# Four graph-network layers over 6250 nodes and 200000 edges

A Trainium2 kernel in raw Bass, and a series of changes to it. Each change is traced through the code, then its result is given.

Edges are handled in 196 groups of 1024, and nodes in 49 blocks of 128; each group has a table entry that gives the first and end block of its range, and an engine loops over those blocks as pairs of a group and a block. In layer 0, Pool gathers source rows into four slots, the scalar engine builds `away` and the one-hot `onehot_th`, the vector engine keeps a running maximum per node, and the tensor engine looks up per-edge values into PSUM bank 4. The group's weighted rows are summed one group later: the vector engine writes half one-hots, the tensor engine multiplies them with the rows into banks 2 and 3, and the vector engine adds the result into `A` with a rescale for the changed maximum. Semaphores compared with per-engine pair counters order the look stage (`s_away`, `s_ot`, `s_q`, `s_look`, `s_away_free`) and the sum stage (`half_ready`, `half_done`). Semaphores counted per group (`s_ee`, `s_num`, `s_w_`, `s_scaled`) join the two stages.

## The inputs

The reference program's inputs, by name, type and shape:

~~~text
x: float32 [6250, 128]
src: int32 [200000]
dst: int32 [200000]
edge_attr_64: float32 [200000, 64]
edge_type_40: int32 [200000]
edge_weight: float32 [200000]
L0_gnn_W: float32 [128, 128]
L0_gnn_attn_w: float32 [1, 256]
L0_gnn_rel_emb: float32 [40, 1]
L0_gnn_bias_w: float32 [128]
L1_gnn_W_l: float32 [128, 128]
L1_gnn_W_r: float32 [128, 128]
L2_gnn_W_rel1: float32 [128, 128]
L2_gnn_b_rel1: float32 [128]
L2_gnn_W_root1: float32 [128, 128]
L2_gnn_W_rel2: float32 [128, 128]
L2_gnn_b_rel2: float32 [128]
L2_gnn_W_root2: float32 [128, 128]
L2_gnn_W_rel3: float32 [128, 128]
L2_gnn_b_rel3: float32 [128]
L2_gnn_W_root3: float32 [128, 128]
L3_gnn_W1: float32 [64, 128]
L3_gnn_b1: float32 [128]
L3_gnn_W2: float32 [128, 128]
L3_gnn_b2: float32 [128]
L3_gnn_Wl: float32 [128, 128]
L3_gnn_bl: float32 [128]
~~~

## The kernel

This version passes the check below. Parts that the changes do not touch are left out, as marked.

~~~python
from contextlib import ExitStack
import concourse.bass as bass
import concourse.mybir as mybir
from concourse.alu_op_type import AluOpType as ALU
P = 128
F = 128
N_NODES = 6250
N_EDGES = 200000
N_RELS = 40
N_RBF = 64
NB = -(-N_NODES // P)
NP_ = NB * P
TILES = 8
GE = TILES * P
NG = -(-N_EDGES // GE)
EP = NG * GE
SLOTS = 4
TURNS = NG // SLOTS
PAD_NODE = NP_ - 1
assert NG % SLOTS == 0 and TURNS == NB and PAD_NODE >= N_NODES
HG = NG // 2
ZW = F + 4
S_SRC, S_DST, S_PARTS = F, F + 1, 2 * (F + 2)
PARTS = 4
MW = F + 1
HUGE = 3.0e38
TINY = 1.0e-30
EPS = 1.0e-5
SLOPE = 0.01
C_IDENT, C_TRI, C_ONES, C_NODE, C_GROUP = 0, P, 2 * P, 3 * P, 3 * P + NB
C_SPREAD = C_GROUP + 2
C_WIDTH = C_SPREAD + GE
FAR = 2.0 ** 51
# ... lines 34 to 37 left out
AX = mybir.AxisListType.X
ACT = mybir.ActivationFunctionType
def build_program(nc, T, out):
    ctx = ExitStack()
    with ctx:
        def sb(name, shape, dt=f32):
            return ctx.enter_context(nc.sbuf_tensor(name, shape, dt))
        live = []
        def sem(name):
            live.append(nc.alloc_semaphore(name=name))
            return live[-1]
# ... lines 49 to 51 left out
                def _(e):
                    nc.clear_and_free_semaphores(list(live))
                    e.drain()
            live.clear()
        def dram(name, shape, dt=f32):
            return nc.dram_tensor(name, shape, dt, kind="Internal").ap()
# ... lines 58 to 69 left out
        W = {n: sb("w_" + n, [P, F + 2 if n == "L0_gnn_Wt" else F]) for n in names}
# ... lines 71 to 81 left out
        X = sb("X", [P, NB * F])
        A = sb("A", [P, NB * ZW])
        H = sb("H", [P, NB * F])
# ... lines 85 to 103 left out
        wide = ctx.enter_context(nc.psum_tensor("wide", [P, GE], f32))
        bank = [None, None] + [ctx.enter_context(nc.psum_tensor(f"bank{k}", [P, 512], f32)) for k in range(2, 8)]
        def A_(w):
            return A[:, 0:NB * w].rearrange("p (b f) -> p b f", f=w)
# ... lines 108 to 117 left out
        with nc.Block() as block:
            @block.sync
            def _(e):
                e.dma_start(consts[:, :], T["consts"][:, 0:C_SPREAD]).then_inc(s_small, 16)
                e.dma_start(onehot_t[0:PARTS * TILES, :], T["consts"][0:PARTS * TILES, C_SPREAD:C_WIDTH]
                            ).then_inc(s_small, 16)
                e.dma_start(src_i[:, :], T["src_c"]).then_inc(s_edge, 16)
                e.dma_start(dst_bc[:, 0, 0:GE], T["dst_row"][0:P, :]).then_inc(s_gd, 16)
                e.dma_start(dst_bc[0:NG - P, 1, 0:GE], T["dst_row"][P:NG, :]).then_inc(s_gd, 16)
                e.dma_start(X[:, :].rearrange("p (b f) -> p b f", f=F),
                            T["x"].rearrange("(b p) f -> p b f", p=P)).then_inc(s_edge, 16)
                e.dma_start(weight[:, :], T["weight_c"]).then_inc(s_edge, 16)
                e.dma_start(iota[:, :], T["iota"].to_broadcast([P, NP_])).then_inc(s_iota, 16)
                e.wait_ge(s_rng, 1)
                e.dma_start(range_dst[0:P, :], small[:, 4:6].bitcast(i32)).then_inc(s_rng_out, 16)
                e.dma_start(range_dst[P:NG, :], small[0:NG - P, 6:8].bitcast(i32)).then_inc(s_rng_out, 16)
                e.wait_ge(s_rng_out, 32)
                e.dma_start(table_dst[:, :], range_dst.rearrange("(a g) c -> a (g c)", a=1)).then_inc(s_rng_in, 16)
                e.wait_ge(s_rng_in, 16)
                e.wait_ge(s_iota, 16)
            @block.scalar
            def _(e):
                e.dma_start(dst_f[:, :].bitcast(i32), T["dst_c"]).then_inc(s_edge, 16)
                e.dma_start(type_f[:, :].bitcast(i32), T["type_c"]).then_inc(s_edge, 16)
                for n in names:
                    e.dma_start(W[n][:, 0:F], T[n]).then_inc(s_w, 16)
                    n_w[0] += 16
                e.dma_start(attn[:, :], T["attn"]).then_inc(s_w, 16)
                e.dma_start(b1_col[:, :], T["b1_col"]).then_inc(s_w, 16)
                e.dma_start(rel_row[:, :], T["rel_row"].to_broadcast([P, N_RELS])).then_inc(s_w, 16)
                n_w[0] += 48
                for n in bias_names:
                    e.dma_start(bias[n][:, :], T[n].to_broadcast([P, F])).then_inc(s_w, 16)
                    n_w[0] += 16
                e.wait_ge(s_w, n_w[0])
# ... lines 153 to 183 left out
        def node_products(tag, parts, w_out, finish, store=None):
            s_t, s_tc, s_o, s_f = sem(tag + "_t"), sem(tag + "_tc"), sem(tag + "_o"), sem(tag + "_f")
            k = len(parts)
            def run(block):
# ... lines 188 to 208 left out
                def _(e):
                    for b in range(NB):
                        e.wait_ge(s_t, b + 1)
                        if b >= 2:
                            e.wait_ge(s_o, b - 1)
                        e.copy(tT[:, b % 2, 0:k * P], wide[:, 512 * (b % 2):512 * (b % 2) + k * P]).then_inc(s_tc, 1)
                @block.vector
                def _(e):
                    for b in range(NB):
                        e.wait_ge(s_o, b + 1)
                        finish(e, b, bank[2 + b % 2])
                        e.drain().then_inc(s_f, 1)
                    if store:
                        store(e)
            return run
        def layernorm(tag, to):
            s_v, s_sd, s_y, s_st = sem(tag + "_v"), sem(tag + "_sd"), sem(tag + "_y"), sem(tag + "_st")
            with nc.Block() as block:
                @block.vector
                def _(e):
                    for b in range(NB):
                        e.bn_stats(stats[:, :], Xv[:, b, :])
                        e.drain()
                        e.bn_aggr(mv[:, b, :], stats[:, :])
                        e.drain()
                    e.tensor_scalar(rstd[:, :], mv[:, :, 1], EPS, None, ALU.add).then_inc(s_v, 1)
                    e.wait_ge(s_sd, 1)
                    e.reciprocal(rstd[:, :], rstd[:, :])
                    e.drain()
                    for b in range(NB):
                        e.tensor_scalar(Xv[:, b, :], Xv[:, b, :], mv[:, b, 0:1], rstd[:, b:b + 1],
                                        ALU.subtract, ALU.mult)
                    e.drain().then_inc(s_y, 1)
                @block.scalar
                def _(e):
                    e.wait_ge(s_v, 1)
                    e.activation(rstd[:, :], rstd[:, :], ACT.Sqrt).then_inc(s_sd, 1)
                @block.sync
                def _(e):
                    e.wait_ge(s_y, 1)
                    if to is not None:
                        store_nodes(e, to, Xv, s_st)
        def store_nodes(e, to, view, s_st):
            if to is out:
                full = N_NODES // P
                e.dma_start(out[0:full * P, :].rearrange("(b p) f -> p b f", p=P), view[:, 0:full, :]).then_inc(s_st, 16)
                e.dma_start(out[full * P:N_NODES, :], view[0:N_NODES - full * P, full, :]).then_inc(s_st, 16)
                e.wait_ge(s_st, 32)
            else:
                e.dma_start(to.rearrange("(b p) f -> p b f", p=P), view).then_inc(s_st, 16)
                e.wait_ge(s_st, 16)
        def range_registers(e, tag):
            return e.alloc_register(tag + "_first"), e.alloc_register(tag + "_end")
        def block_range(e, table, g, regs):
            e.load(list(regs), table[0:1, bass.ds(2 * g, 2)])
            return (e.snap(regs[0], min_val=0, max_val=NB - 1), e.snap(regs[1], min_val=1, max_val=NB))
        def mark(e, s):
            e.matmul(bank[7][0:1, 0:1], lhsT=one_col[:, 0:1], rhs=one_col[:, 0:1], start=True, stop=True).then_inc(s, 1)
        def pe_sums(e, lo, hi, half_ready, half_done, group_rows, width, c):
            with e.Fori(lo, hi):
                e.reg_add(c, c, 1)
                for h in range(2):
                    e.wait_ge(half_ready[h], c)
                    for t in range(4 * h, 4 * h + 4):
                        ins = e.matmul(bank[2 + h][:, 0:width], lhsT=onehot[:, t, :], rhs=group_rows[:, t, 0:width],
                                       start=(t == 4 * h), stop=(t == 4 * h + 3))
                    ins.then_inc(half_done[h], 1)
        def half_onehot(e, h, b, ids):
            return e.tensor_tensor(onehot[:, 4 * h:4 * h + 4, :],
                                   iota[:, bass.ds(b * P, P)].unsqueeze(1).to_broadcast([P, 4, P]),
                                   ids.to_broadcast([P, 4, P]), ALU.is_equal)
        def add_half(e, h, b, width, scaled):
            to, new = A[:, bass.ds(b * width, width)], bank[2 + h][:, 0:width]
            if scaled and h == 0:
                e.scalar_tensor_tensor(out=to, in0=to, scalar=scale_now[:, 0:1], in1=new, op0=ALU.mult, op1=ALU.add)
            else:
                e.tensor_tensor(to, to, new, ALU.add)
        def dve_sums_begin(e, tag, half_done, width):
            e.memset(A[:, 0:NB * width], 0.0)
            for h in range(2):
                e.memset(bank[2 + h][:, :], 0.0)
            e.drain()
            for h in range(2):
                e.sem_inc(half_done[h], 1)
            last_b = e.alloc_register(tag + "_last_b")
            e.reg_mov(last_b, 0)
            return counter(e, tag + "_dve_pairs"), last_b
        def dve_sums(e, lo, hi, half_ready, half_done, ids_of, c, last_b, width, scale=None):
            with e.Fori(lo, hi) as b:
                e.reg_add(c, c, 1)
                before = e.snap(last_b)
                for h in range(2):
                    e.wait_ge(half_done[h], c)
                    e.sem_inc(note["dve"], 1)
                    add_half(e, h, before, width, scale is not None)
                    half_onehot(e, h, b, ids_of(h)).then_inc(half_ready[h], 1)
                    if h == 0:
                        e.drain()
                if scale is not None:
                    e.tensor_copy(scale_now[:, :], scale[:, bass.ds(b, 1)])
                e.reg_mov(last_b, b)
                e.drain()
        def dve_sums_end(e, half_done, c, last_b, width, scaled=False):
            before = e.snap(last_b)
            e.reg_add(c, c, 1)
            for h in range(2):
                e.wait_ge(half_done[h], c)
                e.sem_inc(note["dve"], 1)
                add_half(e, h, before, width, scaled)
                e.drain()
        def counter(e, name):
            c = e.alloc_register(name)
            e.reg_mov(c, 0)
            return c
        def gathers(tag, table, width, s_free):
            s_idx = sem(tag + "_idx")
            s_rows = [sem(f"{tag}_rows{s}") for s in range(SLOTS)]
            def run(block):
                @block.gpsimd
                def _(e):
                    with e.Fori(0, TURNS) as i:
                        for s in range(SLOTS):
                            e.wait_ge(s_free[s], i + 1)
                            e.tensor_copy(idx[:, s, :], src_i[:, bass.ds(i * (SLOTS * TILES) + s * TILES, TILES)]
                                          ).then_inc(s_idx, 1)
                            e.wait_ge(s_idx, i * SLOTS + (s + 1))
                            e.sem_inc(note["pool"], 1)
                            for t in range(TILES):
                                e.indirect_dma_start(
                                    out=rows[:, s, t, 0:width], out_offset=None, in_=table,
                                    in_offset=bass.IndirectOffsetOnAxis(ap=idx[:, s, t:t + 1], axis=0),
                                ).then_inc(s_rows[s], 16)
            return run, s_rows
        def load_dst_bc(e, s_free_, s_in):
            with e.Fori(0, TURNS) as i:
                for s in range(SLOTS):
                    k = s % 2
                    e.wait_ge(s_free_[k], i * 2 + (s // 2 + 1))
                    e.dma_start(dst_bc[:, k, :], T["dst_row"][bass.ds(i * SLOTS + s, 1), :].to_broadcast([P, GE])
                                ).then_inc(s_in[k], 16)
        note = {n: nc.alloc_semaphore(name="note_" + n) for n in ("dve", "pe", "act", "pool")}
# ... lines 350 to 353 left out
            def _(e):
                e.matmul(bank[7][:, 0:2], lhsT=W["L0_gnn_W"][:, :], rhs=attn[:, :], start=True, stop=True
                         ).then_inc(s_wa, 1)
            @block.vector
            def _(e):
                e.wait_ge(s_wa, 1)
                e.tensor_copy(W0[:, F:F + 2], bank[7][:, 0:2]).then_inc(s_wc, 1)
                e.wait_ge(s_wc, 1)
# ... lines 362 to 364 left out
        def finish_z(e, b, ps):
            e.tensor_copy(Z[:, b, 0:F + 2], ps[:, 0:F + 2])
            e.tensor_copy(s_dst_n[:, b:b + 1], ps[:, S_DST:S_DST + 1])
            if b < N_RELS:
                e.tensor_scalar(mask[:, :], type_f[:, :], float(b), rel_row[:, b:b + 1], ALU.is_equal, ALU.mult)
                e.drain()
                if b:
                    e.tensor_tensor(rel[:, :], rel[:, :], mask[:, :], ALU.add)
                else:
                    e.tensor_copy(rel[:, :], mask[:, :])
        Z = A_(ZW)
        Z_parts = A[:, 0:NB * ZW].bitcast(bf16).rearrange("p (b f) -> p b f", f=2 * ZW)[:, :, S_PARTS:S_PARTS + PARTS]
# ... lines 377 to 382 left out
        with nc.Block() as block:
            @block.vector
            def _(e):
                e.tensor_copy(Z_parts[:, :, 0], Z[:, :, S_SRC])
                e.memset(Z_parts[:, :, 3], 0.0)
                e.drain()
                e.tensor_tensor(rest[:, :], Z[:, :, S_SRC], Z_parts[:, :, 0], ALU.subtract)
                e.drain()
                e.tensor_copy(Z_parts[:, :, 1], rest[:, :])
                e.drain()
                e.tensor_tensor(rest[:, :], rest[:, :], Z_parts[:, :, 1], ALU.subtract)
                e.drain()
                e.tensor_copy(Z_parts[:, :, 2], rest[:, :])
                e.drain().then_inc(s_parts, 1)
                e.tensor_copy(s_dst_p[:, :, 0], s_dst_n[:, :])
                e.tensor_scalar(far_node[:, :], node_id, -FAR, None, ALU.mult)
                e.drain()
                e.tensor_tensor(rest[:, :], s_dst_n[:, :], s_dst_p[:, :, 0], ALU.subtract)
                e.drain()
                e.tensor_copy(s_dst_p[:, :, 1], rest[:, :])
                e.drain()
                e.tensor_tensor(s_dst_p[:, :, 2], rest[:, :], s_dst_p[:, :, 1], ALU.subtract)
                e.drain()
            @block.sync
            def _(e):
                e.wait_ge(s_parts, 1)
                store_nodes(e, z_table, Z, s_zst)
# ... lines 410 to 417 left out
        q = sb("q", [P, 6], bf16)
        m_now = sb("m_now", [P, 3])
        look_sum = sb("look_sum", [P, TILES * 6])
        look_all = sb("look_all", [P, TILES, 2])
        e_edge = sb("e_edge", [P, TILES])
        num = sb("num", [P, TILES])
        row_scale = sb("row_scale", [P, TILES])
        s_src_p = sb("s_src_p", [P, PARTS * TILES], bf16)
        s_src_t = sb("s_src_t", [PARTS * TILES, P], bf16)
        rows_h = rows[:, :, :, :].rearrange("p s t w -> p (s t w)").bitcast(bf16).rearrange(
            "p (s t w) -> p s t w", s=SLOTS, t=TILES)
        s_free = [sem(f"l0_free{s}") for s in range(SLOTS)]
        run_gather, s_rows = gathers("l0g", z_table, ZW, s_free)
        s_bc = [sem(f"l0_bc{k}") for k in range(2)]
        s_bcf = [sem(f"l0_bcf{k}") for k in range(2)]
        s_ot, s_away, s_away_free, s_picked, s_turned, s_brought, s_sbc, s_q, s_look, s_ee, s_num, s_w_, s_scaled = (
            sem("l0_" + n) for n in ("ot", "away", "away_free", "picked", "turned", "brought", "sbc", "q", "look", "ee", "num", "w", "scaled"))
        half_ready, half_done = ([sem(f"l0_{n}{h}") for h in range(2)] for n in ("ready_half", "done_half"))
        look = bank[4][:, 0:6 * TILES]
        with nc.Block() as block:
            run_gather(block)
            @block.sync
            def _(e):
                load_dst_bc(e, s_bcf, s_bc)
            @block.scalar
            def _(e):
                def bring(g, i, s):
                    e.wait_ge(s_rows[s], (i + 1) * 16 * TILES)
                    e.sem_inc(note["act"], 1)
                    e.copy(s_src_p[:, :].rearrange("p (t k) -> p t k", k=PARTS),
                           rows_h[:, s, :, S_PARTS:S_PARTS + PARTS]).then_inc(s_picked, 1)
                    e.wait_ge(s_turned, g + 1)
                    e.sem_inc(note["act"], 1)
                    e.copy(s_src_t[:, :], bank[5][0:PARTS * TILES, 0:P]).then_inc(s_brought, 1)
                def scale_rows(g, s):
                    e.wait_ge(s_w_, g + 1)
                    e.sem_inc(note["act"], 1)
                    for t in range(TILES):
                        ins = e.activation(rows[:, s, t, 0:F], rows[:, s, t, 0:F], ACT.Copy,
                                           scale=row_scale[:, t:t + 1])
                    ins.then_inc(s_scaled, 1)
                c = counter(e, "l0_act_pairs")
                regs = range_registers(e, "l0_act")
                before = e.alloc_register("l0_act_before")
                for k in range(2):
                    e.sem_inc(s_bcf[k], 1)
                e.reg_mov(before, 0)
                e.sem_inc(s_away_free, 1)
                bring(0, 0, 0)
                with e.Fori(0, TURNS) as i:
                    for s in range(SLOTS):
                        g, k = i * SLOTS + s, s % 2
                        lo, hi = block_range(e, table_dst, g, regs)
                        e.wait_ge(s_bc[k], (i * 2 + (s // 2 + 1)) * 16)
                        e.sem_inc(note["act"], 1)
                        with e.Fori(lo, hi) as b:
                            e.wait_ge(s_ot, c)
                            e.wait_ge(s_look, c)
                            e.reg_add(c, c, 1)
                            e.wait_ge(s_away_free, c)
                            e.sem_inc(note["act"], 1)
                            e.activation(away[:, :], dst_bc[:, k, :], ACT.Square, scale=FAR,
                                         bias=far_node[:, bass.ds(b, 1)]).then_inc(s_away, 1)
                            e.wait_ge(s_away, c)
                            e.sem_inc(note["act"], 1)
                            ins = e.activation(onehot_th, away[:, :], ACT.Relu, scale=-1.0, bias=one_f[:, 0:1])
                            ins.then_inc(s_ot, 1)
                        e.drain().then_inc(s_bcf[k], 1)
                        if s:
                            scale_rows(g - 1, s - 1)
                        else:
                            with e.If(i > 0):
                                scale_rows(e.snap(before, min_val=0, max_val=NG - 1), SLOTS - 1)
                        if s < SLOTS - 1:
                            bring(g + 1, i, s + 1)
                        else:
                            with e.If(i < TURNS - 1):
                                bring(g + 1, i + 1, 0)
                        e.wait_ge(s_ee, g + 1)
                        e.sem_inc(note["act"], 1)
                        e.activation(num[:, :], e_edge[:, :], ACT.Exp)
                        e.activation(m_scale[:, k, :], m_step[:, k, :], ACT.Exp).then_inc(s_num, 1)
                    e.reg_mov(before, i * SLOTS + (SLOTS - 1))
                scale_rows(NG - 1, SLOTS - 1)
            @block.tensor
            def _(e):
                c = counter(e, "l0_pe_looks")
                c2 = counter(e, "l0_pe_pairs")
                regs = range_registers(e, "l0_pe")
                regs2 = range_registers(e, "l0_pe2")
                before = e.alloc_register("l0_pe2_before")
                e.reg_mov(before, 0)
                def spread_s(g):
                    e.wait_ge(s_picked, g + 1)
                    e.sem_inc(note["pe"], 1)
                    e.matmul(bank[5][0:PARTS * TILES, 0:P], lhsT=s_src_p[:, :],
                             rhs=ident_h[:, :], start=True, stop=True).then_inc(s_turned, 1)
                    e.wait_ge(s_brought, g + 1)
                    e.sem_inc(note["pe"], 1)
                    for t in range(TILES):
                        ins = e.matmul(wide[:, t * P:(t + 1) * P],
                                       lhsT=spread[:, t * P:(t + 1) * P], rhs=s_src_t[:, :], start=True, stop=True)
                    ins.then_inc(s_sbc, 1)
                def sums(g, s):
                    lo, hi = block_range(e, table_dst, g, regs2)
                    e.wait_ge(s_scaled, g + 1)
                    e.sem_inc(note["pe"], 1)
                    pe_sums(e, lo, hi, half_ready, half_done, rows[:, s, :, :], MW, c2)
                    mark(e, s_free[s])
                for s in range(SLOTS):
                    e.sem_inc(s_free[s], 1)
                spread_s(0)
                with e.Fori(0, TURNS) as i:
                    for s in range(SLOTS):
                        g = i * SLOTS + s
                        lo, hi = block_range(e, table_dst, g, regs)
                        with e.Fori(lo, hi):
                            e.reg_add(c, c, 1)
                            e.wait_ge(s_ot, c)
                            e.wait_ge(s_q, c)
                            e.sem_inc(note["pe"], 1)
                            for t in range(TILES):
                                ins = e.matmul(look[:, 6 * t:6 * t + 6], lhsT=onehot_th[:, t * P:(t + 1) * P],
                                               rhs=q[:, :], start=True, stop=True)
                            ins.then_inc(s_look, 1)
                        if s < SLOTS - 1:
                            spread_s(g + 1)
                        else:
                            with e.If(i < TURNS - 1):
                                spread_s(g + 1)
                        if s:
                            sums(g - 1, s - 1)
                        else:
                            with e.If(i > 0):
                                sums(e.snap(before, min_val=0, max_val=NG - 1), SLOTS - 1)
                    e.reg_mov(before, i * SLOTS + (SLOTS - 1))
                sums(NG - 1, SLOTS - 1)
            @block.vector
            def _(e):
                e.memset(s_max[:, :], -HUGE)
                e.memset(m_node[:, :], -HUGE * SLOPE)
                e.memset(m_step[:, :, :], 0.0)
                e.memset(scale_now[:, :], 1.0)
                c2, last_b = dve_sums_begin(e, "l0", half_done, MW)
                c = counter(e, "l0_dve_looks")
                regs = range_registers(e, "l0_dve")
                regs2 = range_registers(e, "l0_dve2")
                before = e.alloc_register("l0_dve2_before")
                e.reg_mov(before, 0)
                def sums(g, k):
                    lo, hi = block_range(e, table_dst, g, regs2)
                    dve_sums(e, lo, hi, half_ready, half_done,
                             lambda h: dst_f[:, bass.ds(g * TILES + 4 * h, 4)].unsqueeze(2), c2, last_b, MW,
                             m_scale[:, k, :])
                with e.Fori(0, TURNS) as i:
                    for s in range(SLOTS):
                        g, k = i * SLOTS + s, s % 2
                        lo, hi = block_range(e, table_dst, g, regs)
                        e.memset(look_sum[:, :], 0.0)
                        with e.Fori(lo, hi) as b:
                            e.reg_add(c, c, 1)
                            e.tensor_copy(small[:, 16:17], s_max[:, bass.ds(b, 1)])
                            e.tensor_copy(m_now[:, 1:2], s_dst_n[:, bass.ds(b, 1)])
                            e.tensor_copy(q[:, 0:3], s_dst_p[:, bass.ds(b, 1), 0:3].rearrange("p a k -> p (a k)"))
                            e.drain()
                            e.wait_ge(s_away, c)
                            e.wait_ge(s_sbc, g + 1)
                            e.sem_inc(note["dve"], 1)
                            e.tensor_tensor_reduce(out=hid[:, :], in0=wide[:, :], in1=away[:, :], scale=1.0,
                                                   scalar=small[:, 16:17], op0=ALU.subtract, op1=ALU.max,
                                                   accum_out=small[:, 17:18])
                            e.drain().then_inc(s_away_free, 1)
                            e.tensor_tensor(small[:, 19:20], small[:, 17:18], m_now[:, 1:2], ALU.add)
                            e.drain()
                            e.scalar_tensor_tensor(out=m_now[:, 0:1], in0=small[:, 19:20], scalar=SLOPE,
                                                   in1=small[:, 19:20], op0=ALU.mult, op1=ALU.max)
                            e.drain()
                            e.tensor_copy(q[:, 3:4], m_now[:, 0:1])
                            e.drain()
                            e.tensor_tensor(m_now[:, 1:2], m_now[:, 0:1], q[:, 3:4], ALU.subtract)
                            e.drain()
                            e.tensor_copy(q[:, 4:5], m_now[:, 1:2])
                            e.drain()
                            e.tensor_tensor(q[:, 5:6], m_now[:, 1:2], q[:, 4:5], ALU.subtract).then_inc(s_q, 1)
                            e.tensor_copy(s_max[:, bass.ds(b, 1)], small[:, 17:18])
                            e.tensor_tensor(m_step[:, k, bass.ds(b, 1)], m_node[:, bass.ds(b, 1)], m_now[:, 0:1],
                                            ALU.subtract)
                            e.drain()
                            e.tensor_copy(m_node[:, bass.ds(b, 1)], m_now[:, 0:1])
                            e.wait_ge(s_look, c)
                            e.sem_inc(note["dve"], 1)
                            e.tensor_tensor(look_sum[:, :], look_sum[:, :], look, ALU.add)
                            e.drain()
                        e.tensor_reduce(look_all[:, :, :].rearrange("p t c -> p (t c)"),
                                        look_sum[:, :].rearrange("p (n k) -> p n k", k=3), AX, ALU.add)
                        e.drain()
                        e.tensor_tensor(e_edge[:, :], rows[:, s, :, S_SRC], look_all[:, :, 0], ALU.add)
                        e.drain()
                        e.scalar_tensor_tensor(out=e_edge[:, :], in0=e_edge[:, :], scalar=SLOPE, in1=e_edge[:, :],
                                               op0=ALU.mult, op1=ALU.max)
                        e.drain()
                        e.tensor_tensor(e_edge[:, :], e_edge[:, :], look_all[:, :, 1], ALU.subtract).then_inc(s_ee, 1)
                        e.wait_ge(s_num, g + 1)
                        e.sem_inc(note["dve"], 1)
                        e.tensor_copy(rows[:, s, :, F], num[:, :])
                        e.tensor_tensor(row_scale[:, :], num[:, :], rel[:, bass.ds(g * TILES, TILES)], ALU.mult)
                        e.drain().then_inc(s_w_, 1)
                        if s:
                            sums(g - 1, 1 - k)
                        else:
                            with e.If(i > 0):
                                sums(e.snap(before, min_val=0, max_val=NG - 1), 1 - k)
                    e.reg_mov(before, i * SLOTS + (SLOTS - 1))
                sums(NG - 1, (NG - 1) % 2)
                dve_sums_end(e, half_done, c2, last_b, MW, True)
        rden = sb("rden", [P, NB])
        A0 = A_(MW)
        with nc.Block() as block:
            @block.vector
            def _(e):
                e.tensor_scalar(rden[:, :], A0[:, :, F], TINY, None, ALU.max)
                e.drain()
                e.reciprocal(rden[:, :], rden[:, :])
                e.drain()
                for b in range(NB):
                    e.scalar_tensor_tensor(out=Xv[:, b, :], in0=A0[:, b, 0:F], scalar=rden[:, b:b + 1],
                                           in1=Xv[:, b, :], op0=ALU.mult, op1=ALU.add)
                e.drain()
                e.tensor_tensor(Xv, Xv, bias["L0_gnn_bias_w"][:, :].unsqueeze(1).to_broadcast([P, NB, F]), ALU.add)
                e.memset(rows[:, :, :, F], 1.0)
                e.drain()
        layernorm("l0n", x_tables[0])
        release_semaphores()
        def sum_pass(tag, table, weighted, extra):
# ... lines 652 to 656 left out
            with nc.Block() as block:
                run_gather(block)
                if weighted:
                    @block.scalar
                    def _(e):
                        with e.Fori(0, TURNS) as i:
                            for s in range(SLOTS):
                                e.wait_ge(s_rows[s], (i + 1) * 16 * TILES)
                                e.sem_inc(note["act"], 1)
                                for t in range(TILES):
                                    ins = e.activation(
                                        rows[:, s, t, 0:F], rows[:, s, t, 0:F], ACT.Copy,
                                        scale=weight[:, bass.ds(i * (SLOTS * TILES) + (s * TILES + t), 1)])
                                ins.then_inc(s_ready[s], 1)
                @block.tensor
                def _(e):
                    c = counter(e, tag + "_pe_pairs")
                    regs = range_registers(e, tag + "_pe")
                    for s in range(SLOTS):
                        e.sem_inc(s_free[s], 1)
                    with e.Fori(0, TURNS) as i:
                        for s in range(SLOTS):
                            lo, hi = block_range(e, table_dst, i * SLOTS + s, regs)
                            if weighted:
                                e.wait_ge(s_ready[s], i + 1)
                            else:
                                e.wait_ge(s_rows[s], (i + 1) * 16 * TILES)
                            e.sem_inc(note["pe"], 1)
                            pe_sums(e, lo, hi, half_ready, half_done, rows[:, s, :, :], width, c)
                            mark(e, s_free[s])
                @block.vector
                def _(e):
                    c, last_b = dve_sums_begin(e, tag, half_done, width)
                    regs = range_registers(e, tag + "_dve")
                    with e.Fori(0, TURNS) as i:
                        if extra:
                            extra(e, i)
                        for s in range(SLOTS):
                            g = i * SLOTS + s
                            lo, hi = block_range(e, table_dst, g, regs)
                            dve_sums(e, lo, hi, half_ready, half_done,
                                     lambda h: dst_f[:, bass.ds(g * TILES + 4 * h, 4)].unsqueeze(2), c, last_b, width)
                    dve_sums_end(e, half_done, c, last_b, width)
        def count_bucket(e, i):
            e.tensor_scalar(mask[:, :], src_block[:, :], iota[:, bass.ds(i, 1)], None, ALU.is_equal)
            e.drain()
            e.tensor_reduce(tot[:, bass.ds(i, 1)], mask[:, :], AX, ALU.add)
        def place_bucket(e, i):
            e.tensor_scalar(mask[:, :], src_block[:, :], iota[:, bass.ds(i, 1)], None, ALU.is_equal)
            e.tensor_copy(small[:, 20:21], base[:, bass.ds(i, 1)])
            e.drain()
            e.tensor_tensor_scan(cum[:, :], mask[:, :], mask[:, :], small[:, 20:21], ALU.add, ALU.max)
            e.drain()
            e.copy_predicated(pos[:, :], mask[:, :].bitcast(u32), cum[:, :])
            e.drain()
# ... lines 712 to 715 left out
            def _(e):
                e.matmul(bank[4][:, 0:NB], lhsT=tri, rhs=tot[:, :], start=True, stop=True)
                e.matmul(bank[5][:, 0:NB], lhsT=ones, rhs=tot[:, :], start=True, stop=True).then_inc(s_ps, 1)
# ... lines 719 to 740 left out
            def _(e):
                e.wait_ge(s_base, 1)
                for c in range(2):
                    e.dma_start(range_src[c * HG:(c + 1) * HG, :], small[0:HG, 28 + 2 * c:30 + 2 * c].bitcast(i32)
                                ).then_inc(s_ro, 16)
                e.wait_ge(s_ro, 32)
                e.dma_start(table_src[:, :], range_src.rearrange("(a g) c -> a (g c)", a=1)).then_inc(s_ri, 16)
                e.wait_ge(s_ri, 16)
# ... lines 749 to 751 left out
            def _(e):
                e.tensor_scalar(rden[:, :], A1[:, :, F], 1.0, None, ALU.max)
                e.drain()
                e.reciprocal(rden[:, :], rden[:, :])
                e.drain()
                for b in range(NB):
                    e.tensor_scalar(A1[:, b, 0:F], A1[:, b, 0:F], rden[:, b:b + 1], None, ALU.mult)
                e.drain()
        def add_to_x(e, b, ps):
            e.tensor_tensor(Xv[:, b, :], Xv[:, b, :], ps[:, 0:F], ALU.add)
# ... lines 762 to 791 left out
                    def _(e):
                        store_nodes(e, x_tables[2 + k], Hv, s_hst)
        layernorm("l2n", None)
        release_semaphores()
        def finish_h(e, b, ps):
            e.tensor_tensor(Hv[:, b, :], ps[:, 0:F], bias["L3_gnn_bl"][:, :], ALU.add)
# ... lines 798 to 802 left out
            def _(e):
                e.tensor_scalar(pos[:, :], pos[:, :], -1.0, None, ALU.add).then_inc(s_pos, 1)
                e.wait_ge(s_pos, 1)
                e.tensor_copy(pos_i[:, :], pos[:, :]).then_inc(s_pos, 1)
                e.wait_ge(s_pos, 2)
# ... lines 808 to 816 left out
        with nc.Block() as block:
            @block.sync
            def _(e):
                with e.Fori(0, TURNS) as i:
                    for s in range(SLOTS):
                        k = s % 2
                        e.wait_ge(s_bcf[k], i * 2 + (s // 2 + 1))
                        e.dma_start(dst_bc[:, k, :], T["dst_row"][bass.ds(i * SLOTS + s, 1), :].to_broadcast([P, GE])
                                    ).then_inc(s_bc[k], 16)
                        e.wait_ge(s_atf[k], i * 2 + (s // 2 + 1))
                        e.dma_start(attr[:, k, :], T["attr_t"][bass.ds(i * SLOTS + s, 1), :, :].rearrange(
                            "a p n -> (a p) n")).then_inc(s_at[k], 16)
            @block.tensor
            def _(e):
# ... lines 831 to 834 left out
                with e.Fori(0, TURNS) as i:
                    for s in range(SLOTS):
# ... lines 837 to 855 left out
                        with e.Fori(lo, hi) as b:
                            e.reg_add(c, c, 1)
                            e.wait_ge(s_ot, c)
                            e.sem_inc(s_nt, 1)
                            for t in range(TILES):
# ... lines 861 to 865 left out
            def _(e):
                with e.Fori(0, NG) as g:
                    e.wait_ge(s_mm1, g + 1)
                    for h in range(2):
                        ins = e.activation(hid[:, h * 512:(h + 1) * 512], wide[:, h * 512:(h + 1) * 512], ACT.Relu, bias=b1_col[:, 0:1])
                    ins.then_inc(s_hid, 1)
            @block.vector
            def _(e):
# ... lines 874 to 878 left out
                with e.Fori(0, TURNS) as i:
                    for s in range(SLOTS):
# ... lines 881 to 885 left out
                        with e.Fori(lo, hi) as b:
                            e.reg_add(c, c, 1)
                            e.tensor_scalar(onehot_t[:, :], dst_bc[:, k, :], node_id[:, bass.ds(b, 1)], None, ALU.is_equal)
                            e.drain().then_inc(s_ot, 1)
                            e.wait_ge(s_g, c)
                            for h in range(2):
# ... lines 892 to 909 left out
            def _(e):
                with e.Fori(0, TURNS) as i:
                    for s in range(SLOTS):
                        e.wait_ge(s_msg, i * SLOTS + (s + 1))
                        e.tensor_copy(idx[:, s, :], pos_i[:, bass.ds(i * (SLOTS * TILES) + s * TILES, TILES)]
                                      ).then_inc(s_idx, 1)
                        e.wait_ge(s_idx, i * SLOTS + (s + 1))
                        e.sem_inc(s_nt, 1)
                        for t in range(TILES):
                            e.indirect_dma_start(
                                out=sorted_rows, out_offset=bass.IndirectOffsetOnAxis(ap=idx[:, s, t:t + 1], axis=0),
                                in_=rows[:, s, t, 0:MW], in_offset=None).then_inc(s_scat[s], 16)
                for s in range(SLOTS):
                    e.wait_ge(s_scat[s], TURNS * 16 * TILES)
# ... lines 924 to 930 left out
            def _(e):
                with e.Fori(0, TURNS) as i:
                    for s in range(SLOTS):
                        e.wait_ge(s_inf[s], i + 1)
                        e.dma_start(msgs[s], sorted_v[bass.ds(i * SLOTS + s, 1), :, :].rearrange("a p n -> (a p) n")
                                    ).then_inc(s_in[s], 16)
            @block.tensor
            def _(e):
                c = counter(e, "l3b_pe_pairs")
                regs = range_registers(e, "l3b_pe")
                for s in range(SLOTS):
                    e.sem_inc(s_inf[s], 1)
                with e.Fori(0, TURNS) as i:
                    for s in range(SLOTS):
                        lo, hi = block_range(e, table_src, i * SLOTS + s, regs)
                        e.wait_ge(s_in[s], (i + 1) * 16)
                        e.sem_inc(note["pe"], 1)
                        pe_sums(e, lo, hi, half_ready, half_done, msgs[s].rearrange("p (t w) -> p t w", w=MW), F, c)
                        mark(e, s_inf[s])
            @block.vector
            def _(e):
                c, last_b = dve_sums_begin(e, "l3b", half_done, F)
                regs = range_registers(e, "l3b_dve")
                with e.Fori(0, TURNS) as i:
                    for s in range(SLOTS):
                        lo, hi = block_range(e, table_src, i * SLOTS + s, regs)
                        e.wait_ge(s_in[s], (i + 1) * 16)
                        e.sem_inc(note["dve"], 1)
                        mv_ = msgs[s].rearrange("p (t w) -> p t w", w=MW)
                        dve_sums(e, lo, hi, half_ready, half_done, lambda h: mv_[:, 4 * h:4 * h + 4, F:F + 1], c, last_b, F)
                dve_sums_end(e, half_done, c, last_b, F)
                e.tensor_tensor(X[:, :], X[:, :], A[:, 0:NB * F], ALU.add)
                e.drain()
        layernorm("l3n", out)
def kernel(**inputs):
# ... lines 966 to 973 left out
    def columns(v):
        return np.ascontiguousarray(v.reshape(NG, P, TILES).transpose(1, 0, 2).reshape(P, NG * TILES))
# ... lines 976 to 1014 left out
    T = {n: nc.dram_tensor("in_" + n, v.shape, mybir.dt.from_np(v.dtype), kind="ExternalInput").ap()
         for n, v in feeds.items()}
    out = nc.dram_tensor("out_0", (N_NODES, F), f32, kind="ExternalOutput").ap()
# ... lines 1018 to 1021 left out
~~~

## The check

Each version is built for the chip and then run in the instruction-level simulator with its race detector on. The run must end, and the outputs must be finite and agree with the reference within bounds. A version can fail by a data race (a PSUM bank conflict among them), a semaphore race, a deadlock, NaN or inf, wrong values, a read of memory that it has not written, or a refusal by the build. The simulator fills memory that was never written with NaN and refuses most reads of bytes that still belong to an earlier tile.

## Change 1, to the kernel above

~~~diff
--- before.py
+++ after.py
@@ -463,6 +463,7 @@
                     e.sem_inc(s_bcf[k], 1)
                 e.reg_mov(before, 0)
                 e.sem_inc(s_away_free, 1)
+                e.sem_inc(s_look, 1)
                 bring(0, 0, 0)
                 with e.Fori(0, TURNS) as i:
                     for s in range(SLOTS):
@@ -471,14 +472,13 @@
                         e.wait_ge(s_bc[k], (i * 2 + (s // 2 + 1)) * 16)
                         e.sem_inc(note["act"], 1)
                         with e.Fori(lo, hi) as b:
-                            e.wait_ge(s_ot, c)
-                            e.wait_ge(s_look, c)
                             e.reg_add(c, c, 1)
                             e.wait_ge(s_away_free, c)
                             e.sem_inc(note["act"], 1)
                             e.activation(away[:, :], dst_bc[:, k, :], ACT.Square, scale=FAR,
                                          bias=far_node[:, bass.ds(b, 1)]).then_inc(s_away, 1)
                             e.wait_ge(s_away, c)
+                            e.wait_ge(s_look, c)
                             e.sem_inc(note["act"], 1)
                             ins = e.activation(onehot_th, away[:, :], ACT.Relu, scale=-1.0, bias=one_f[:, 0:1])
                             ins.then_inc(s_ot, 1)
@@ -560,6 +560,8 @@
                 e.memset(scale_now[:, :], 1.0)
                 c2, last_b = dve_sums_begin(e, "l0", half_done, MW)
                 c = counter(e, "l0_dve_looks")
+                c_next = counter(e, "l0_dve_looks_and_one")
+                e.reg_add(c_next, c_next, 1)
                 regs = range_registers(e, "l0_dve")
                 regs2 = range_registers(e, "l0_dve2")
                 before = e.alloc_register("l0_dve2_before")
@@ -576,6 +578,7 @@
                         e.memset(look_sum[:, :], 0.0)
                         with e.Fori(lo, hi) as b:
                             e.reg_add(c, c, 1)
+                            e.reg_add(c_next, c_next, 1)
                             e.tensor_copy(small[:, 16:17], s_max[:, bass.ds(b, 1)])
                             e.tensor_copy(m_now[:, 1:2], s_dst_n[:, bass.ds(b, 1)])
                             e.tensor_copy(q[:, 0:3], s_dst_p[:, bass.ds(b, 1), 0:3].rearrange("p a k -> p (a k)"))
~~~

The change primes s_look once on the scalar engine, drops that engine's two waits before the Square, waits on s_look before the Relu, and adds a vector-engine counter c_next. Two things are to be checked: whether the Relu overwrites onehot_th only after the previous look matmuls have read it, and whether the vector engine's wait on s_look covers the matmuls that fill look for the same pair.

The Relu of pair n runs with `c` = n behind `e.wait_ge(s_look, c)`. `s_look` is 1 after the priming and gains 1 from the eighth look matmul of each pair, so the value n means n - 1 finished pairs. Pair 1 passes on the priming, and every later Relu writes `onehot_th` after the preceding pair's matmuls have read it. This place holds.

On the vector engine `c` is 1 in the first pair. `c_next` is 2 there, but no wait names it: the wait ahead of the addition is still `e.wait_ge(s_look, c)`. The primed value satisfies it before any look matmul has run.

The tensor engine starts its eight matmuls into `look`, in `bank[4]`, once `s_ot` and `s_q` reach 1. The vector engine raises `s_q` itself, updates `s_max`, `m_step` and `m_node`, and then reads all 48 columns of `look`. Its last tie to the tensor engine is `s_sbc`, raised before those matmuls. A vector read and tensor writes of one PSUM bank are unordered in the first pair, which is a data race.

Verdict: it fails with a data race.

Result: the version failed with a data race.

~~~text
PsumBankConflict: PSUM bank conflict (core 0): DVE READ(bank4) and the earlier PE WRITE(bank4) both use PSUM bank 4, partitions 0-31, and nothing orders them: the earlier instruction is PE instruction #116 and engine DVE is only synchronized with PE instructions through #108. Two engines may not access one 2048-byte PSUM bank within the same 32-partition quadrant at the same time, reads included and whether or not their bytes overlap (here partitions 0-127 on PE and 0-127 on DVE): the bank is one single-ported RAM per partition and the hardware does not arbitrate. On trn2 the NEFF runs to completion and NRT reports TRAINIUM_NC_ERROR_TYPE_PSUM_COLLISION (NRT_EXEC_COMPLETED_WITH_ERR, code 1004), a colliding read can return corrupted data and a colliding Activation or DVE write is mostly dropped; measured for every pairing of a PE write, an Activation read or write and a DVE read or write in one block, clean across quadrants and across banks. Order the two with a semaphore wait, or put them on different banks. (neuron-cc's scheduler fences such pairs, in a pass concourse does not run; Tile serializes the accesses to each PSUM bank.)
[cut]
~~~

## Change 2, to the kernel above

~~~diff
--- before.py
+++ after.py
@@ -471,14 +471,13 @@
                         e.wait_ge(s_bc[k], (i * 2 + (s // 2 + 1)) * 16)
                         e.sem_inc(note["act"], 1)
                         with e.Fori(lo, hi) as b:
-                            e.wait_ge(s_ot, c)
-                            e.wait_ge(s_look, c)
                             e.reg_add(c, c, 1)
                             e.wait_ge(s_away_free, c)
                             e.sem_inc(note["act"], 1)
                             e.activation(away[:, :], dst_bc[:, k, :], ACT.Square, scale=FAR,
                                          bias=far_node[:, bass.ds(b, 1)]).then_inc(s_away, 1)
                             e.wait_ge(s_away, c)
+                            e.wait_ge(s_look, c)
                             e.sem_inc(note["act"], 1)
                             ins = e.activation(onehot_th, away[:, :], ACT.Relu, scale=-1.0, bias=one_f[:, 0:1])
                             ins.then_inc(s_ot, 1)
@@ -560,6 +559,8 @@
                 e.memset(scale_now[:, :], 1.0)
                 c2, last_b = dve_sums_begin(e, "l0", half_done, MW)
                 c = counter(e, "l0_dve_looks")
+                c_next = counter(e, "l0_dve_looks_and_one")
+                e.reg_add(c_next, c_next, 1)
                 regs = range_registers(e, "l0_dve")
                 regs2 = range_registers(e, "l0_dve2")
                 before = e.alloc_register("l0_dve2_before")
@@ -576,6 +577,7 @@
                         e.memset(look_sum[:, :], 0.0)
                         with e.Fori(lo, hi) as b:
                             e.reg_add(c, c, 1)
+                            e.reg_add(c_next, c_next, 1)
                             e.tensor_copy(small[:, 16:17], s_max[:, bass.ds(b, 1)])
                             e.tensor_copy(m_now[:, 1:2], s_dst_n[:, bass.ds(b, 1)])
                             e.tensor_copy(q[:, 0:3], s_dst_p[:, bass.ds(b, 1), 0:3].rearrange("p a k -> p (a k)"))
@@ -604,7 +606,7 @@
                                             ALU.subtract)
                             e.drain()
                             e.tensor_copy(m_node[:, bass.ds(b, 1)], m_now[:, 0:1])
-                            e.wait_ge(s_look, c)
+                            e.wait_ge(s_look, c_next)
                             e.sem_inc(note["dve"], 1)
                             e.tensor_tensor(look_sum[:, :], look_sum[:, :], look, ALU.add)
                             e.drain()
~~~

The change moves the scalar engine's s_look wait to just before the Relu, after c is advanced, drops its s_ot wait, and makes the vector engine wait on s_look for c_next. Two things are to be checked: whether s_look can reach c before each Relu into onehot_th, and whether s_look can reach c_next before each addition of look into look_sum.

In the scalar engine's first pass `e.reg_add(c, c, 1)` makes `c` 1, the Square passes on the primed `s_away_free`, and `e.wait_ge(s_look, c)` stands ahead of the Relu. `s_look` is 0: no line primes it, and only the eighth look matmul of a pair raises it. The tensor engine stands before its first look matmul at `e.wait_ge(s_ot, c)` with `c` = 1. `s_ot` is 0, and only the Relu raises it. The Relu waits for the matmuls of its own pair, and they wait for the Relu.

On the vector engine `c_next` is 1 before the loop and 2 in the first pair, so its wait asks for two finished pairs. The second pair needs `s_q` at 2, which this engine raises in its next pass, behind that wait. This is a second circle, although the first already holds `s_look` at 0.

Pool then stops at `s_free[0]`, 1 of 2, for want of a `mark`, and the sync engine at `s_bcf[0]`, 1 of 2, for want of the scalar engine's drain. All five stand still: deadlock.

Verdict: it deadlocks.

Result: the version deadlocked.

~~~text
DeadlockException: Deadlock detected!
simulate(): machine quiescent with 5 timeline(s) still parked — deadlock:
  Core 0: PE waits for ACT, ACT waits for PE.
  The program has branches, so an instruction said to be still to come may never run.
  Core 0: PE is stuck at I-1464 (EventSemaphore, just before kernel.py:539): l0_ot (Sem133) is 0 and must be >= 1. ACT I-1182 (Activation, kernel.py:482) would add 1, but comes 1 instruction after I-1181, where ACT is stuck; 3 more instructions would add to it.
  Core 0: ACT is stuck at I-1181 (EventSemaphore, just before kernel.py:482): l0_look (Sem141) is 0 and must be >= 1. PE I-1472 (Matmult, kernel.py:539) would add 1, but comes 8 instructions after I-1464, where PE is stuck; 3 more instructions would add to it.
[cut]
~~~

## Change 3, to the kernel above

~~~diff
--- before.py
+++ after.py
@@ -262,6 +262,11 @@
         def block_range(e, table, g, regs):
             e.load(list(regs), table[0:1, bass.ds(2 * g, 2)])
             return (e.snap(regs[0], min_val=0, max_val=NB - 1), e.snap(regs[1], min_val=1, max_val=NB))
+        def same_range(e, regs):
+            return (e.snap(regs[0], min_val=0, max_val=NB - 1), e.snap(regs[1], min_val=1, max_val=NB))
+        def keep_range(e, regs, kept):
+            for new, old in zip(regs, kept):
+                e.reg_mov(old, new)
         def mark(e, s):
             e.matmul(bank[7][0:1, 0:1], lhsT=one_col[:, 0:1], rhs=one_col[:, 0:1], start=True, stop=True).then_inc(s, 1)
         def pe_sums(e, lo, hi, half_ready, half_done, group_rows, width, c):
@@ -316,9 +321,9 @@
                 e.sem_inc(note["dve"], 1)
                 add_half(e, h, before, width, scaled)
                 e.drain()
-        def counter(e, name):
+        def counter(e, name, first=0):
             c = e.alloc_register(name)
-            e.reg_mov(c, 0)
+            e.reg_mov(c, first)
             return c
         def gathers(tag, table, width, s_free):
             s_idx = sem(tag + "_idx")
@@ -456,13 +461,14 @@
                         ins = e.activation(rows[:, s, t, 0:F], rows[:, s, t, 0:F], ACT.Copy,
                                            scale=row_scale[:, t:t + 1])
                     ins.then_inc(s_scaled, 1)
-                c = counter(e, "l0_act_pairs")
+                c = counter(e, "l0_act_pairs", 1)
                 regs = range_registers(e, "l0_act")
                 before = e.alloc_register("l0_act_before")
                 for k in range(2):
                     e.sem_inc(s_bcf[k], 1)
                 e.reg_mov(before, 0)
-                e.sem_inc(s_away_free, 1)
+                for first in (s_away, s_ot, s_q, s_look, s_away_free, s_away_free):
+                    e.sem_inc(first, 1)
                 bring(0, 0, 0)
                 with e.Fori(0, TURNS) as i:
                     for s in range(SLOTS):
@@ -501,10 +507,12 @@
                 scale_rows(NG - 1, SLOTS - 1)
             @block.tensor
             def _(e):
-                c = counter(e, "l0_pe_looks")
+                c = counter(e, "l0_pe_looks", 1)
                 c2 = counter(e, "l0_pe_pairs")
                 regs = range_registers(e, "l0_pe")
                 regs2 = range_registers(e, "l0_pe2")
+                e.reg_mov(regs2[0], 0)
+                e.reg_mov(regs2[1], 1)
                 before = e.alloc_register("l0_pe2_before")
                 e.reg_mov(before, 0)
                 def spread_s(g):
@@ -519,7 +527,7 @@
                                        lhsT=spread[:, t * P:(t + 1) * P], rhs=s_src_t[:, :], start=True, stop=True)
                     ins.then_inc(s_sbc, 1)
                 def sums(g, s):
-                    lo, hi = block_range(e, table_dst, g, regs2)
+                    lo, hi = same_range(e, regs2)
                     e.wait_ge(s_scaled, g + 1)
                     e.sem_inc(note["pe"], 1)
                     pe_sums(e, lo, hi, half_ready, half_done, rows[:, s, :, :], MW, c2)
@@ -550,6 +558,7 @@
                         else:
                             with e.If(i > 0):
                                 sums(e.snap(before, min_val=0, max_val=NG - 1), SLOTS - 1)
+                        keep_range(e, regs, regs2)
                     e.reg_mov(before, i * SLOTS + (SLOTS - 1))
                 sums(NG - 1, SLOTS - 1)
             @block.vector
~~~

The change starts the scalar and tensor engines' look counters at one, primes five semaphores, and makes the tensor engine's sums reuse a kept block range. Two things are to be checked: whether regs2 on the tensor engine holds the summed group's range at each call of sums, and whether the vector engine's waits on s_away and s_look with its c cover the current pair's away and look.

On the tensor engine `block_range` loads `regs` for group g, and `sums(g - 1, s - 1)` takes its range from `regs2`. `keep_range(e, regs, regs2)` runs after that call and moves group g's two values into `regs2`, so each call of `sums` finds those of the group before. The call under `e.If(i > 0)` finds what was kept at `s` = 3 of the preceding turn, and the call after the loop finds group `NG - 1`. This place holds.

The priming list sets `s_away` and `s_look` to 1. The scalar and tensor engines start `c` at 1 and number the first pair 2. The vector engine keeps `counter(e, "l0_dve_looks")`, so its first pair has `c` = 1, and `e.wait_ge(s_away, c)` passes on the priming alone.

Its next wait, `s_sbc` at 1, reaches back only to `bring(0, 0, 0)`, which the scalar engine runs before its first Square. `tensor_tensor_reduce` therefore reads `away` unordered against the Square that writes it: a data race. The wait on `s_look` is short by one too, but stands later in the same pass.

Verdict: it fails with a data race.

Result: the version failed with a data race.

~~~text
RaceCondition: Single-core race (core 0)
READ(away) without proper synchronization with prior op WRITE(away) which is Activation instruction #76, but this READ is only synchronized with Activation instructions through #75.
Prior Instruction I-1185 : ACT Activation out=[dt.float32@away_set:[[1024, 128], [1, 1024]]] in=[dt.int32@dst_bc_set:[[2048, 128], [1, 1024]], dt.float32@far_node_set:R[Activation_tmp_1183][[49, 128], [1, 1]], 2251799813685248, 0] func=ActivationFunctionType.Square  update:S[l0_away]++1
[cut]
~~~

## Change 4, to the kernel above

~~~diff
--- before.py
+++ after.py
@@ -589,14 +589,12 @@
                             e.drain().then_inc(s_away_free, 1)
                             e.tensor_tensor(small[:, 19:20], small[:, 17:18], m_now[:, 1:2], ALU.add)
                             e.drain()
-                            e.scalar_tensor_tensor(out=m_now[:, 0:1], in0=small[:, 19:20], scalar=SLOPE,
-                                                   in1=small[:, 19:20], op0=ALU.mult, op1=ALU.max)
+                            for m_to in (m_now[:, 0:1], q[:, 3:4]):
+                                e.scalar_tensor_tensor(out=m_to, in0=small[:, 19:20], scalar=SLOPE,
+                                                       in1=small[:, 19:20], op0=ALU.mult, op1=ALU.max)
                             e.drain()
-                            e.tensor_copy(q[:, 3:4], m_now[:, 0:1])
-                            e.drain()
-                            e.tensor_tensor(m_now[:, 1:2], m_now[:, 0:1], q[:, 3:4], ALU.subtract)
-                            e.drain()
-                            e.tensor_copy(q[:, 4:5], m_now[:, 1:2])
+                            for m_rest in (m_now[:, 1:2], q[:, 4:5]):
+                                e.tensor_tensor(m_rest, m_now[:, 0:1], q[:, 3:4], ALU.subtract)
                             e.drain()
                             e.tensor_tensor(q[:, 5:6], m_now[:, 1:2], q[:, 4:5], ALU.subtract).then_inc(s_q, 1)
                             e.tensor_copy(s_max[:, bass.ds(b, 1)], small[:, 17:18])
~~~

The change writes q[:, 3:4] and q[:, 4:5] by repeating the arithmetic with q as output, in place of copies from m_now, and removes two drains. Two things are to be checked: whether the directly written pieces of q equal the values the copies gave, and whether a remaining drain separates every write of m_now and q from the vector instructions that read it.

`q[:, 3:4]` was a bfloat16 copy of the fp32 `m_now[:, 0:1]`. The same `scalar_tensor_tensor` now runs twice on an unchanged `small[:, 19:20]`, once per output. The Trainium skill's page "VectorE: DVE Perf Modes" gives the engine fp32 arithmetic internally, so both results are equal before the store, and `q` receives the one rounding that the copy made. `q[:, 4:5]` is likewise the fp32 difference rounded on its store, the value formerly copied from `m_now[:, 1:2]`.

A drain precedes the two `scalar_tensor_tensor` instructions, and neither reads the other's output. A drain follows before the two subtractions, which read `m_now[:, 0:1]` and `q[:, 3:4]` and write `m_now[:, 1:2]` and `q[:, 4:5]`. Another drain stands before the last subtraction, which reads both of those and raises `s_q`, so all six columns are written by then.

The old `m_now[:, 1:2]` was last read by the addition two drains earlier. The tensor engine's reads of the old `q` ended before this engine passed its `s_look` wait in the preceding pass.

Verdict: it passes the check.

Result: the version passed the check.

## Change 5, on top of change 4

This one passes the check and is taken as given; later changes start from it.

~~~diff
--- before.py
+++ after.py
@@ -262,6 +262,11 @@
         def block_range(e, table, g, regs):
             e.load(list(regs), table[0:1, bass.ds(2 * g, 2)])
             return (e.snap(regs[0], min_val=0, max_val=NB - 1), e.snap(regs[1], min_val=1, max_val=NB))
+        def same_range(e, regs):
+            return (e.snap(regs[0], min_val=0, max_val=NB - 1), e.snap(regs[1], min_val=1, max_val=NB))
+        def keep_range(e, regs, kept):
+            for new, old in zip(regs, kept):
+                e.reg_mov(old, new)
         def mark(e, s):
             e.matmul(bank[7][0:1, 0:1], lhsT=one_col[:, 0:1], rhs=one_col[:, 0:1], start=True, stop=True).then_inc(s, 1)
         def pe_sums(e, lo, hi, half_ready, half_done, group_rows, width, c):
@@ -316,9 +321,9 @@
                 e.sem_inc(note["dve"], 1)
                 add_half(e, h, before, width, scaled)
                 e.drain()
-        def counter(e, name):
+        def counter(e, name, first=0):
             c = e.alloc_register(name)
-            e.reg_mov(c, 0)
+            e.reg_mov(c, first)
             return c
         def gathers(tag, table, width, s_free):
             s_idx = sem(tag + "_idx")
@@ -456,13 +461,14 @@
                         ins = e.activation(rows[:, s, t, 0:F], rows[:, s, t, 0:F], ACT.Copy,
                                            scale=row_scale[:, t:t + 1])
                     ins.then_inc(s_scaled, 1)
-                c = counter(e, "l0_act_pairs")
+                c = counter(e, "l0_act_pairs", 1)
                 regs = range_registers(e, "l0_act")
                 before = e.alloc_register("l0_act_before")
                 for k in range(2):
                     e.sem_inc(s_bcf[k], 1)
                 e.reg_mov(before, 0)
-                e.sem_inc(s_away_free, 1)
+                for first in (s_away, s_ot, s_q, s_look, s_away_free, s_away_free):
+                    e.sem_inc(first, 1)
                 bring(0, 0, 0)
                 with e.Fori(0, TURNS) as i:
                     for s in range(SLOTS):
@@ -501,10 +507,12 @@
                 scale_rows(NG - 1, SLOTS - 1)
             @block.tensor
             def _(e):
-                c = counter(e, "l0_pe_looks")
+                c = counter(e, "l0_pe_looks", 1)
                 c2 = counter(e, "l0_pe_pairs")
                 regs = range_registers(e, "l0_pe")
                 regs2 = range_registers(e, "l0_pe2")
+                e.reg_mov(regs2[0], 0)
+                e.reg_mov(regs2[1], 1)
                 before = e.alloc_register("l0_pe2_before")
                 e.reg_mov(before, 0)
                 def spread_s(g):
@@ -519,7 +527,7 @@
                                        lhsT=spread[:, t * P:(t + 1) * P], rhs=s_src_t[:, :], start=True, stop=True)
                     ins.then_inc(s_sbc, 1)
                 def sums(g, s):
-                    lo, hi = block_range(e, table_dst, g, regs2)
+                    lo, hi = same_range(e, regs2)
                     e.wait_ge(s_scaled, g + 1)
                     e.sem_inc(note["pe"], 1)
                     pe_sums(e, lo, hi, half_ready, half_done, rows[:, s, :, :], MW, c2)
@@ -550,6 +558,7 @@
                         else:
                             with e.If(i > 0):
                                 sums(e.snap(before, min_val=0, max_val=NG - 1), SLOTS - 1)
+                        keep_range(e, regs, regs2)
                     e.reg_mov(before, i * SLOTS + (SLOTS - 1))
                 sums(NG - 1, SLOTS - 1)
             @block.vector
@@ -559,13 +568,15 @@
                 e.memset(m_step[:, :, :], 0.0)
                 e.memset(scale_now[:, :], 1.0)
                 c2, last_b = dve_sums_begin(e, "l0", half_done, MW)
-                c = counter(e, "l0_dve_looks")
+                c = counter(e, "l0_dve_looks", 1)
                 regs = range_registers(e, "l0_dve")
                 regs2 = range_registers(e, "l0_dve2")
+                e.reg_mov(regs2[0], 0)
+                e.reg_mov(regs2[1], 1)
                 before = e.alloc_register("l0_dve2_before")
                 e.reg_mov(before, 0)
                 def sums(g, k):
-                    lo, hi = block_range(e, table_dst, g, regs2)
+                    lo, hi = same_range(e, regs2)
                     dve_sums(e, lo, hi, half_ready, half_done,
                              lambda h: dst_f[:, bass.ds(g * TILES + 4 * h, 4)].unsqueeze(2), c2, last_b, MW,
                              m_scale[:, k, :])
@@ -615,16 +626,17 @@
                                                op0=ALU.mult, op1=ALU.max)
                         e.drain()
                         e.tensor_tensor(e_edge[:, :], e_edge[:, :], look_all[:, :, 1], ALU.subtract).then_inc(s_ee, 1)
-                        e.wait_ge(s_num, g + 1)
-                        e.sem_inc(note["dve"], 1)
-                        e.tensor_copy(rows[:, s, :, F], num[:, :])
-                        e.tensor_tensor(row_scale[:, :], num[:, :], rel[:, bass.ds(g * TILES, TILES)], ALU.mult)
-                        e.drain().then_inc(s_w_, 1)
                         if s:
                             sums(g - 1, 1 - k)
                         else:
                             with e.If(i > 0):
                                 sums(e.snap(before, min_val=0, max_val=NG - 1), 1 - k)
+                        keep_range(e, regs, regs2)
+                        e.wait_ge(s_num, g + 1)
+                        e.sem_inc(note["dve"], 1)
+                        e.tensor_copy(rows[:, s, :, F], num[:, :])
+                        e.tensor_tensor(row_scale[:, :], num[:, :], rel[:, bass.ds(g * TILES, TILES)], ALU.mult
+                                        ).then_inc(s_w_, 1)
                     e.reg_mov(before, i * SLOTS + (SLOTS - 1))
                 sums(NG - 1, (NG - 1) % 2)
                 dve_sums_end(e, half_done, c2, last_b, MW, True)
~~~

## Change 6, on top of change 5

~~~diff
--- before.py
+++ after.py
@@ -558,7 +558,6 @@
                         else:
                             with e.If(i > 0):
                                 sums(e.snap(before, min_val=0, max_val=NG - 1), SLOTS - 1)
-                        keep_range(e, regs, regs2)
                     e.reg_mov(before, i * SLOTS + (SLOTS - 1))
                 sums(NG - 1, SLOTS - 1)
             @block.vector
~~~

The change removes the tensor engine's keep_range call, which copied regs into regs2 after each group, and leaves the vector engine's call in place. Two things are to be checked: whether regs2 on the tensor engine holds the range of the group that sums handles, and whether the tensor and vector engines run equal numbers of pairs per group, so that half_ready and half_done stay matched.

`e.reg_mov(regs2[0], 0)` and `e.reg_mov(regs2[1], 1)` are now the only writes of `regs2` on the tensor engine. `same_range` gives 0 to 1 at every call, and `pe_sums`, which uses the range only as a trip count, runs one pair per group. The vector engine's `regs2` holds the real range, so `dve_sums` runs one pair per block.

`half_done` is primed to 1, so the vector engine's pair n needs n - 1 tensor pairs. One surplus pair is absorbed, its one-hot being spent on the next group's rows. With 49 blocks over 196 groups, each block boundary inside a group adds another surplus.

Let the second fall in group g. After its sums of g the tensor engine has run g + 1 pairs, so `half_done[0]` is g + 2, and the vector engine waits for g + 3. The tensor engine has moved on to the looks of group g + 2 and waits for `s_q`, which the vector engine raises only behind its sums of g. Neither moves: deadlock, before the wrong sums could be compared.

Verdict: it deadlocks.

Result: the version deadlocked.

~~~text
DeadlockException: Deadlock detected!
simulate(): machine quiescent with 5 timeline(s) still parked — deadlock:
  Core 0: PE waits for DVE, DVE waits for PE.
  The program has branches, so an instruction said to be still to come may never run.
  Core 0: PE is stuck at I-1555 (EventSemaphore, just before kernel.py:548): l0_q (Sem140) is 44 and must be >= 45. DVE I-1850 (TensorTensor, kernel.py:609) adds 1 on each pass of its loop, and DVE is stuck in that loop at I-1889; 3 more instructions would add to it.
  Core 0: DVE is stuck at I-1889 (EventSemaphore, just before kernel.py:288): l0_done_half0 (Sem148) is 41 and must be >= 42. PE I-1523 (Matmult, kernel.py:278) adds 1 on each pass of its loop, and PE is stuck in that loop at I-1555; 4 more instructions would add to it.
[cut]
~~~

## Change 7, on top of change 5

~~~diff
--- before.py
+++ after.py
@@ -507,7 +507,7 @@
                 scale_rows(NG - 1, SLOTS - 1)
             @block.tensor
             def _(e):
-                c = counter(e, "l0_pe_looks", 1)
+                c = counter(e, "l0_pe_looks")
                 c2 = counter(e, "l0_pe_pairs")
                 regs = range_registers(e, "l0_pe")
                 regs2 = range_registers(e, "l0_pe2")
~~~

The change starts the tensor engine's look counter c at zero, while the scalar and vector engines' look counters and the primed semaphores stay as they were. Two things are to be checked: whether the wait on s_ot with c ensures that onehot_th holds the current pair before the look matmuls read it, and whether the wait on s_q with c ensures the same of q.

`counter(e, "l0_pe_looks")` starts `c` at 0, so the first look pair waits with `c` = 1. The scalar engine's priming loop has already put `s_ot` at 1, ahead of `bring(0, 0, 0)`, and the Relu of pair 1 takes it to 2. `e.wait_ge(s_ot, c)` thus passes with no Relu done. The last real tie to the scalar engine is `s_brought` in `spread_s(0)`.

From that point the tensor engine has eight 128-column matmuls, about 107 ns each with a cold clock, 0.86 µs in all. The scalar engine has a Square and a Relu of 1024 elements; at the 0.833 ns per element on the Trainium skill's page "ScalarE: Activation LUTs" they take 1.7 µs. The look matmuls read `onehot_th` on all 128 partitions before the Relu has filled it. The printed load into `onehot_t` fills only `0:PARTS * TILES`, 32 partitions.

`s_q` is primed to 1 as well, so `e.wait_ge(s_q, c)` passes before the vector engine has completed `q`. The same first matmul takes both operands too early and reads memory not yet written.

Verdict: it reads memory that it has not written, or goes out of bounds.

Result: the version read memory that it had not written, or went out of bounds.

~~~text
RuntimeError: Attempt to read data for sbuf tensor onehot_t (id: 43) accessed memory that's partially uninitialized
~~~
